# A change to a kernel

A Trainium2 kernel in Tile for eight cores. Each change is traced through the code before it is run; then its result is given, and at the end why.

## The inputs

From the reference program:

~~~python
kernel_name = 'mk_decoder_postln_d1_seqx_r8_08af9e'
~~~

The reference program's inputs, by name, type and shape, before any split over the cores:

~~~text
x: bfloat16 [2, 256, 512]
ctx_4096: bfloat16 [2, 512, 512]
L0_attn_A_log: bfloat16 [512, 16]
L0_attn_D: bfloat16 [512]
L0_attn_x_proj_w: bfloat16 [48, 512]
L0_attn_dt_proj_w: bfloat16 [512, 16]
L0_attn_dt_proj_b: bfloat16 [512]
L0_xattn_Wq: bfloat16 [512, 4096]
L0_xattn_Wk: bfloat16 [512, 1024]
L0_xattn_Wv: bfloat16 [512, 1024]
L0_xattn_Wo: bfloat16 [4096, 512]
L0_xattn_q_norm_w: bfloat16 [128]
L0_xattn_k_norm_w: bfloat16 [128]
L0_ffn_W_gate: bfloat16 [512, 8]
L0_ffn_b_gate: bfloat16 [8]
L0_ffn_W_e: bfloat16 [8, 512, 512]
L0_ffn_b_e: bfloat16 [8, 512]
~~~

## The kernel

This version passes the check below. Lines that stand in the diff are not repeated here, as marked.

~~~python
from concourse import mybir
import concourse.bass as bass
BF = mybir.dt.bfloat16
FH = mybir.dt.float16
F32 = mybir.dt.float32
U32 = mybir.dt.uint32
I32 = mybir.dt.int32
ET = mybir.EngineType
ACT = mybir.ActivationFunctionType
ALU = mybir.AluOpType
RG = [list(range(8))]
def input_shard_spec():
    quad = ("core_b", "hbm")
    return {
        "x": ("core_a", None, None),
        "ctx_4096": ("core_a", None, None),
        "L0_attn_A_log": (quad, None),
        "L0_attn_D": (quad,),
        "L0_attn_dt_proj_w": (quad, None),
        "L0_attn_dt_proj_b": (quad,),
        "L0_xattn_Wq": (None, quad),
        "L0_xattn_Wk": (None, quad),
# ... lines 23 to 89 stand in the diff
        P.memset(mean1b[:], 1.0 / 512)
# ... lines 91 to 99 stand in the diff
        P.affine_select(out=drow[:], in_=drow[:], pattern=[[-32, 4], [0, 128]], compare_op=ALU.is_equal,
                        fill=0.0, base=0, channel_multiplier=1)
        sel = sb([128, 2, 2, 2, 16], FH, "sel")
        P.memset(sel[:], 0.0)
        idv = identh[:].rearrange("p (b r t) -> p b r t", b=2, r=4)
        selv = sb([128, 2, 16], FH, "selv")
        P.tensor_add(selv[:], idv[:, :, 0], idv[:, :, 1])
        P.tensor_add(selv[:], selv[:], idv[:, :, 2])
        for hh in range(2):
# ... lines 109 to 417 stand in the diff
        V.max(top[:], lg[:])
        msk = sb([128, 8], F32, "msk")
        V.tensor_scalar(msk[:], lg[:], top[:, 1:2], 0.5, ALU.is_ge, ALU.mult)
        mj = sb([128, 4], F32, "mj")
# ... lines 422 to 441 stand in the diff
        o = sb([64, 512], BF, "o")
        layer_norm(r_ps, o, "b")
        gat = sb([128, 4, 512], BF, "gat")
        with tc.collective(replica_groups=RG, shared_outs=[gat[:]], sems=1) as cc:
            (recv,) = cc.sems
            cc.remote_dma_broadcast_einops(gat[:], o[:], remote_sem=recv, repeat="R (h t) f -> S (R t) h f",
                                           sizes={"h": 4})
            cc.wait_inc(recv, 16, acquire=[gat[:]])
        SY.dma_start(out=outs[0].rearrange("b (h p) d -> p (b h) d", p=128), in_=gat[:])
~~~

## The check

Each version is built for the chip and then run in the instruction-level simulator with its race detector on. The run must end, and the outputs must be finite and agree with the reference within bounds. A version can fail by a data race, a semaphore race, a deadlock, NaN or inf, wrong values, a read of memory that it has not written, or a refusal by the build. The simulator fills memory that was never written with NaN and refuses most reads of bytes that still belong to an earlier tile. Tile gives a tile its slot at its first write; tiles of one tag take their slots in the order in which the code first writes them, while other ready work may be reordered; a deadlock over slots is found when the kernel is built.

## Change 1, to the kernel above

~~~diff
--- before.py
+++ after.py
@@ -23,67 +23,183 @@
         "L0_xattn_Wv": (None, quad),
         "L0_xattn_Wo": (quad, None),
     }
+BANK = 2048
+LIMIT = 3600.0
 def kernel(tc, ins, outs):
     nc = tc.nc
     V, S, P, T, SY = nc.vector, nc.scalar, nc.gpsimd, nc.tensor, nc.sync
     with tc.sbuf_pool(name="cst", bufs=1) as cst, tc.sbuf_pool(name="wrk", bufs=2) as wrk, \
-            tc.psum_pool(name="psa", bufs=2) as psa, tc.psum_pool(name="psb", bufs=4) as psb:
-        def A2(name, dt=F32):
-            return psa.tile([128, 1024], dt, name=name, tag="a")
-        def B1(name, shape=(128, 512), dt=F32):
-            return psb.tile(list(shape), dt, name=name, tag="b")
-        def sb(shape, dt, name):
-            return cst.tile(list(shape), dt, name=name)
+            tc.psum_pool(name="ps", bufs=1) as ps:
+        def bank(name, first, n=1, shape=(128, 512), dt=F32):
+            return ps.tile(list(shape), dt, name=name, tag="bank%d_%d" % (first, n), bufs=n, offset=first * BANK)
+        def misc(name, shape=(128, 512), dt=F32):
+            return bank(name, 6, 2, shape, dt)
+        def sb(shape, dt, name, tag=None, bufs=1):
+            return cst.tile(list(shape), dt, name=name, tag=tag or name, bufs=bufs)
+        def after(dma, ins_):
+            tc.add_manual_dep(dma.ins, ins_.ins.name,
+                              mybir.DependencyInfo(mybir.DependencyClass.Sync, mybir.DependencyReason.DATA),
+                              reason="load order")
         S.preload_act_table_set("natural_log_exp_and_others")
         pid = V.partition_id()
         x_sb = sb([128, 2, 512], BF, "x_sb")
-        SY.dma_start(out=x_sb[:], in_=ins["x"][0].rearrange("(t p) d -> p t d", p=128))
+        for t in range(2):
+            SY.dma_start(out=x_sb[:, t], in_=ins["x"][0, t * 128:(t + 1) * 128, :])
+        dtw = sb([128, 16], BF, "dtw")
+        SY.dma_start(out=dtw[:], in_=ins["L0_attn_dt_proj_w"][:, :])
         xpw = sb([48, 512], BF, "xpw")
-        S.dma_start(out=xpw[:], in_=ins["L0_attn_x_proj_w"][:, :])
-        dtw = sb([128, 17], BF, "dtw")
-        S.dma_start(out=dtw[:, 0:16], in_=ins["L0_attn_dt_proj_w"][:, :])
-        S.dma_start(out=dtw[:, 16:17], in_=ins["L0_attn_dt_proj_b"][:].unsqueeze(1))
+        SY.dma_start(out=xpw[:], in_=ins["L0_attn_x_proj_w"][:, :])
         alog = sb([128, 16], BF, "alog")
-        S.dma_start(out=alog[:], in_=ins["L0_attn_A_log"][:, :])
+        SY.dma_start(out=alog[:], in_=ins["L0_attn_A_log"][:, :])
+        dtb = sb([1, 128], BF, "dtb")
+        SY.dma_start(out=dtb[:], in_=ins["L0_attn_dt_proj_b"][:].unsqueeze(0))
         dvec = sb([128, 1], BF, "dvec")
-        S.dma_start(out=dvec[:], in_=ins["L0_attn_D"][:].unsqueeze(1))
+        SY.dma_start(out=dvec[:], in_=ins["L0_attn_D"][:].unsqueeze(1))
+        qnw = sb([128, 1], BF, "qnw")
+        SY.dma_start(out=qnw[:], in_=ins["L0_xattn_q_norm_w"][:].unsqueeze(1))
+        knw = sb([128, 1], BF, "knw")
+        SY.dma_start(out=knw[:], in_=ins["L0_xattn_k_norm_w"][:].unsqueeze(1))
         ctx = sb([128, 4, 512], BF, "ctx")
         SY.dma_start(out=ctx[:], in_=ins["ctx_4096"][0].rearrange("(t p) d -> p t d", p=128))
         wk = sb([128, 4, 256], BF, "wk")
         SY.dma_start(out=wk[:], in_=ins["L0_xattn_Wk"].rearrange("(k p) c -> p k c", p=128))
         wv = sb([128, 4, 256], BF, "wv")
         SY.dma_start(out=wv[:], in_=ins["L0_xattn_Wv"].rearrange("(k p) c -> p k c", p=128))
-        qnw = sb([128, 1], BF, "qnw")
-        SY.dma_start(out=qnw[:], in_=ins["L0_xattn_q_norm_w"][:].unsqueeze(1))
-        knw = sb([128, 1], BF, "knw")
-        SY.dma_start(out=knw[:], in_=ins["L0_xattn_k_norm_w"][:].unsqueeze(1))
         wq = sb([128, 4, 1024], BF, "wq")
         SY.dma_start(out=wq[:], in_=ins["L0_xattn_Wq"].rearrange("(k p) c -> p k c", p=128))
         wo = sb([128, 8, 512], BF, "wo")
-        SY.dma_start(out=wo[:], in_=ins["L0_xattn_Wo"].rearrange("(h p) c -> p h c", p=128))
         wg = sb([128, 4, 8], BF, "wg")
-        SY.dma_start(out=wg[:], in_=ins["L0_ffn_W_gate"].rearrange("(k p) e -> p k e", p=128))
         bg = sb([1, 8], BF, "bg")
-        SY.dma_start(out=bg[:], in_=ins["L0_ffn_b_gate"][:].unsqueeze(0))
-        be = sb([1, 8, 512], BF, "be")
-        SY.dma_start(out=be[:], in_=ins["L0_ffn_b_e"][:, :].unsqueeze(0))
+        be = sb([8, 512], BF, "be")
         we = sb([128, 8, 4, 512], BF, "we")
         ident = sb([128, 128], BF, "ident")
         P.memset(ident[:], 1.0)
         P.affine_select(out=ident[:], in_=ident[:], pattern=[[-1, 128]], compare_op=ALU.is_equal,
                         fill=0.0, base=0, channel_multiplier=1)
+        e1 = sb([128, 128, 16], FH, "e1")
+        for c in range(4):
+            P.tensor_copy(e1[:, c * 32:(c + 1) * 32, :],
+                          ident[:, c * 32:(c + 1) * 32].unsqueeze(2).to_broadcast([128, 32, 16]))
+        onesb = sb([128, 256], BF, "onesb")
+        V.memset(onesb[:], 1.0)
         identh = sb([128, 128], FH, "identh")
-        P.tensor_copy(identh[:], ident[:])
-        identq = sb([128, 128], FH, "identq")
-        P.tensor_scalar_mul(identq[:], ident[:], 0.25)
+        V.tensor_copy(identh[:], ident[:])
+        eps5 = sb([128, 1], F32, "eps5")
+        V.memset(eps5[:], 1e-5)
+        eps6 = sb([128, 1], F32, "eps6")
+        V.memset(eps6[:], 1e-6)
         fold = sb([128, 256], FH, "fold")
         P.memset(fold[:], 1.0)
         P.affine_select(out=fold[:], in_=fold[:], pattern=[[-16, 256]], compare_op=ALU.is_ge,
                         fill=0.0, base=2048, channel_multiplier=1)
         P.affine_select(out=fold[:], in_=fold[:], pattern=[[16, 256]], compare_op=ALU.is_ge,
                         fill=0.0, base=15 - 2048, channel_multiplier=-1)
-        onesb = sb([128, 128], BF, "onesb")
-        P.memset(onesb[:], 1.0)
+        xT_ps = bank("xT_ps", 0, 1, (128, 4, 256), BF)
+        xT = sb([128, 4, 256], BF, "xT")
+        for t in range(2):
+            for k in range(4):
+                T.transpose(xT_ps[:, k, t * 128:(t + 1) * 128], x_sb[:, t, k * 128:(k + 1) * 128], ident[:])
+        V.tensor_copy(xT[:, 0:2], xT_ps[:, 0:2])
+        S.copy(xT[:, 2:4], xT_ps[:, 2:4])
+        dtwT_ps = bank("dtwT_ps", 2, 1, (16, 128), BF)
+        T.transpose(dtwT_ps[:], dtw[:], ident[:])
+        dtwT = sb([16, 128], BF, "dtwT")
+        S.copy(dtwT[:], dtwT_ps[:])
+        w2_ps = bank("w2_ps", 3, 1, (128, 4, 128))
+        for k in range(4):
+            T.matmul(w2_ps[:, k, :], lhsT=xpw[0:16, k * 128:(k + 1) * 128], rhs=dtwT[:], start=True, stop=True)
+        w2 = sb([128, 4, 128], FH, "w2")
+        S.copy(w2[:], w2_ps[:])
+        wp_ps = bank("wp_ps", 1, 1, (128, 4, 48), BF)
+        for k in range(4):
+            T.transpose(wp_ps[:, k, :], xpw[:, k * 128:(k + 1) * 128], ident[0:48, 0:48])
+        z_ps = bank("z_ps", 5, 1, (128, 256))
+        T.matmul(z_ps[:], lhsT=dtb[:], rhs=onesb[0:1, :], start=True, stop=False)
+        for k in range(4):
+            T.matmul(z_ps[:], lhsT=w2[:, k, :], rhs=xT[:, k, :], start=False, stop=k == 3)
+        za = sb([128, 256], F32, "za")
+        S.activation(za[:], z_ps[:], ACT.Abs)
+        S.activation(za[:], za[:], ACT.Exp, scale=-1.0)
+        S.activation(za[:], za[:], ACT.Ln, bias=1.0)
+        dt = sb([128, 256], FH, "dt")
+        V.scalar_tensor_tensor(dt[:], z_ps[:], 0.0, za[:], ALU.max, ALU.add)
+        xo = sb([128, 256], BF, "xo")
+        V.tensor_copy(xo[:], xT[:, bass.ds(pid % 4, 1), :].rearrange("p a f -> p (a f)"))
+        u = sb([128, 256], FH, "u")
+        V.tensor_tensor(u[:], dt[:], xo[:], ALU.mult)
+        wB = sb([128, 4, 8, 16], BF, "wB")
+        V.tensor_copy(wB[:], wp_ps[:, :, 16:32].unsqueeze(2).to_broadcast([128, 4, 8, 16]))
+        wC = sb([128, 4, 8, 16], BF, "wC")
+        V.tensor_copy(wC[:], wp_ps[:, :, 32:48].unsqueeze(2).to_broadcast([128, 4, 8, 16]))
+        amat = sb([128, 16], F32, "amat")
+        S.activation(amat[:], alog[:], ACT.Exp)
+        amh = sb([128, 16], FH, "amh")
+        V.tensor_scalar_mul(amh[:], amat[:], -1.0)
+        ea = sb([128, 128, 16], FH, "ea")
+        for c in range(4):
+            V.tensor_tensor(ea[:, c * 32:(c + 1) * 32, :],
+                            identh[:, c * 32:(c + 1) * 32].unsqueeze(2).to_broadcast([128, 32, 16]),
+                            amh[:].unsqueeze(1).to_broadcast([128, 32, 16]), ALU.mult)
+        bc_ps = bank("bc_ps", 4, 1, (128, 2, 256))
+        for i, w in enumerate((wB, wC)):
+            for k in range(4):
+                T.matmul(bc_ps[:, i, :], lhsT=w[:, k].rearrange("p a b -> p (a b)"), rhs=xT[:, k, :],
+                         start=k == 0, stop=k == 3)
+        bcs = sb([128, 2, 256], FH, "bcs")
+        S.copy(bcs[:], bc_ps[:])
+        d1 = sb([128, 1], F32, "d1")
+        V.tensor_scalar_add(d1[:], dvec[:], 1.0)
+        sg, gates = [], []
+        prev = None
+        for hf in range(2):
+            tsl = slice(hf * 128, hf * 128 + 128)
+            y_ps = bank("y_ps", 4, 1, (128, 128))
+            cur = []
+            for c in range(2):
+                da_ps = ps.tile([128, 1024], F32, name="da_ps", tag="da", bufs=1, offset=0)
+                ub_ps = ps.tile([128, 1024], F32, name="ub_ps", tag="ub", bufs=1, offset=2 * BANK)
+                for q in range(8):
+                    g = c * 8 + q
+                    T.matmul(da_ps[:, q * 128:(q + 1) * 128],
+                             lhsT=ea[:, g * 8:(g + 1) * 8, :].rearrange("p a b -> p (a b)"), rhs=dt[:, tsl],
+                             start=True, stop=True)
+                for q in range(8):
+                    g = c * 8 + q
+                    T.matmul(ub_ps[:, q * 128:(q + 1) * 128],
+                             lhsT=e1[:, g * 8:(g + 1) * 8, :].rearrange("p a b -> p (a b)"), rhs=u[:, tsl],
+                             start=True, stop=True)
+                da = sb([128, 8, 130], F32, "da%d%d" % (hf, c), "da%d" % c)
+                P.memset(da[:, :, 0:2], 0.0)
+                S.activation(da[:, :, 2:130], da_ps[:].rearrange("p (a b) -> p a b", a=8), ACT.Exp)
+                ub = sb([128, 8, 130], FH, "ub%d%d" % (hf, c))
+                if prev is None:
+                    P.memset(ub[:, :, 0:2], 0.0)
+                else:
+                    P.memset(ub[:, :, 0:1], 0.0)
+                    P.tensor_copy(ub[:, :, 1:2], prev[c][:, :, 129:130])
+                us = wrk.tile([128, 8, 128], FH, name="us")
+                S.copy(us[:].rearrange("p a b -> p (a b)"), ub_ps[:])
+                eng = V if (hf == 0 and c == 0) else P
+                eng.tensor_tensor(ub[:, :, 2:130], us[:], bcs[:, 0:1, tsl].to_broadcast([128, 8, 128]), ALU.mult)
+                h = sb([128, 8, 130], FH, "h%d%d" % (hf, c))
+                V.tensor_tensor_scan(h[:].rearrange("p a b -> p (a b)"), da[:].rearrange("p a b -> p (a b)"),
+                                     ub[:].rearrange("p a b -> p (a b)"), 0.0, ALU.mult, ALU.add)
+                hc = wrk.tile([128, 8, 128], FH, name="hc")
+                V.tensor_tensor(hc[:], h[:, :, 2:130], bcs[:, 1:2, tsl].to_broadcast([128, 8, 128]), ALU.mult)
+                for q in range(8):
+                    g = c * 8 + q
+                    T.matmul(y_ps[:], lhsT=fold[:, 128 - g * 8:256 - g * 8], rhs=hc[:, q, :],
+                             start=g == 0, stop=g == 15)
+                cur.append(h)
+            prev = cur
+            s_own = sb([128, 128], FH, "s_own%d" % hf)
+            V.scalar_tensor_tensor(s_own[:], xo[:, tsl], d1[:], y_ps[:], ALU.mult, ALU.add)
+            g1 = sb([128, 8, 128], FH, "sg%d" % hf)
+            with tc.collective(replica_groups=RG, shared_outs=[g1[:]], sems=1) as cc:
+                (recv,) = cc.sems
+                cc.remote_dma_broadcast_einops(g1[:], s_own[:], remote_sem=recv, repeat="R p f -> S p R f")
+                cc.wait_inc(recv, 16, acquire=[g1[:]])
+            sg.append(g1)
         mean1 = sb([128, 128], FH, "mean1")
         P.memset(mean1[:], 1.0 / 512)
         mean1b = sb([128, 128], BF, "mean1b")
@@ -91,9 +207,13 @@
         qcol = sb([128, 15], BF, "qcol")
         P.memset(qcol[:], 0.0)
         P.memset(qcol[:, 7:8], 1.0 / 128)
-        qrow = sb([8, 8, 128], FH, "qrow")
+        qrow = sb([4, 4, 128], FH, "qrow")
         P.memset(qrow[:], 1.0)
-        P.affine_select(out=qrow[:], in_=qrow[:], pattern=[[-1, 8], [0, 128]], compare_op=ALU.is_equal,
+        P.affine_select(out=qrow[:], in_=qrow[:], pattern=[[-1, 4], [0, 128]], compare_op=ALU.is_equal,
+                        fill=0.0, base=0, channel_multiplier=1)
+        erow = sb([8, 4, 2, 64], BF, "erow")
+        P.memset(erow[:], 1.0)
+        P.affine_select(out=erow[:], in_=erow[:], pattern=[[-2, 4], [-1, 2], [0, 64]], compare_op=ALU.is_equal,
                         fill=0.0, base=0, channel_multiplier=1)
         drow = sb([128, 4, 128], BF, "drow")
         P.memset(drow[:], 1.0)
@@ -109,309 +229,250 @@
             P.tensor_add(sel[:, hh, :, hh, :], selv[:], idv[:, :, 3])
         stk = sb([128, 64], FH, "stk")
         P.tensor_add(stk[:], identh[:, 0:64], identh[:, 64:128])
-        eps5 = sb([128, 1], F32, "eps5")
-        P.memset(eps5[:], 1e-5)
-        eps6 = sb([128, 1], F32, "eps6")
-        P.memset(eps6[:], 1e-6)
-        xT_ps = B1("xT_ps", (128, 4, 256), BF)
-        for t in range(2):
-            for k in range(4):
-                T.transpose(xT_ps[:, k, t * 128:(t + 1) * 128], x_sb[:, t, k * 128:(k + 1) * 128], ident[:])
-        xT = sb([128, 4, 256], BF, "xT")
-        V.tensor_copy(xT[:], xT_ps[:])
-        xo = sb([128, 256], BF, "xo")
-        V.tensor_copy(xo[:], xT[:, bass.ds(pid % 4, 1), :].rearrange("p a f -> p (a f)"))
-        wp_ps = B1("wp_ps", (128, 4, 48), BF)
-        for k in range(4):
-            T.transpose(wp_ps[:, k, :], xpw[:, k * 128:(k + 1) * 128], ident[0:48, 0:48])
-        wdt = sb([128, 4, 16], BF, "wdt")
-        S.copy(wdt[:], wp_ps[:, :, 0:16])
-        wB = sb([128, 4, 8, 16], BF, "wB")
-        V.tensor_copy(wB[:], wp_ps[:, :, 16:32].unsqueeze(2).to_broadcast([128, 4, 8, 16]))
-        wC = sb([128, 4, 8, 16], BF, "wC")
-        V.tensor_copy(wC[:], wp_ps[:, :, 32:48].unsqueeze(2).to_broadcast([128, 4, 8, 16]))
-        dtwT_ps = B1("dtwT_ps", (17, 128), BF)
-        T.transpose(dtwT_ps[:], dtw[:], ident[:])
-        dtwT = sb([17, 128], BF, "dtwT")
-        S.copy(dtwT[:], dtwT_ps[:])
-        din_ps = B1("din_ps", (16, 256))
-        for k in range(4):
-            T.matmul(din_ps[:], lhsT=wdt[:, k, :], rhs=xT[:, k, :], start=k == 0, stop=k == 3)
-        din = sb([17, 256], FH, "din")
-        P.memset(din[:], 1.0)
-        V.tensor_copy(din[0:16, :], din_ps[:])
-        z_ps = B1("z_ps", (128, 256))
-        T.matmul(z_ps[:], lhsT=dtwT[:], rhs=din[:], start=True, stop=True)
-        amat = sb([128, 16], F32, "amat")
-        S.activation(amat[:], alog[:], ACT.Exp)
-        ea = sb([128, 128, 16], FH, "ea")
-        V.scalar_tensor_tensor(ea[:], ident[:].unsqueeze(2).to_broadcast([128, 128, 16]), -1.0,
-                               amat[:].unsqueeze(1).to_broadcast([128, 128, 16]), ALU.mult, ALU.mult)
-        e1 = sb([128, 128, 16], FH, "e1")
-        V.tensor_copy(e1[:], ident[:].unsqueeze(2).to_broadcast([128, 128, 16]))
-        bc_ps = B1("bc_ps", (128, 2, 256))
-        for i, w in enumerate((wB, wC)):
-            for k in range(4):
-                T.matmul(bc_ps[:, i, :], lhsT=w[:, k].rearrange("p a b -> p (a b)"), rhs=xT[:, k, :],
-                         start=k == 0, stop=k == 3)
-        bcs = sb([128, 2, 256], FH, "bcs")
-        S.copy(bcs[:], bc_ps[:])
-        za = sb([128, 256], F32, "za")
-        S.activation(za[:], z_ps[:], ACT.Abs)
-        S.activation(za[:], za[:], ACT.Exp, scale=-1.0)
-        S.activation(za[:], za[:], ACT.Ln, bias=1.0)
-        dt = sb([128, 256], FH, "dt")
-        V.scalar_tensor_tensor(dt[:], z_ps[:], 0.0, za[:], ALU.max, ALU.add)
-        u = sb([128, 256], FH, "u")
-        V.tensor_tensor(u[:], dt[:], xo[:], ALU.mult)
-        y_ps = B1("y_ps", (128, 256))
-        for c in range(4):
-            da_ps = A2("da_ps")
-            ub_ps = A2("ub_ps")
-            for q in range(4):
-                g = c * 4 + q
-                sl = slice(q * 256, (q + 1) * 256)
-                T.matmul(da_ps[:, sl], lhsT=ea[:, g * 8:(g + 1) * 8, :].rearrange("p a b -> p (a b)"), rhs=dt[:],
-                         start=True, stop=True)
-                T.matmul(ub_ps[:, sl], lhsT=e1[:, g * 8:(g + 1) * 8, :].rearrange("p a b -> p (a b)"), rhs=u[:],
-                         start=True, stop=True)
-            da = wrk.tile([128, 4, 256], F32, name="da")
-            S.activation(da[:].rearrange("p a b -> p (a b)"), da_ps[:], ACT.Exp)
-            P.memset(da[:, :, 0:1], 0.0)
-            ub = wrk.tile([128, 4, 256], FH, name="ub")
-            S.copy(ub[:].rearrange("p a b -> p (a b)"), ub_ps[:])
-            V.tensor_tensor(ub[:], ub[:], bcs[:, 0:1, :].to_broadcast([128, 4, 256]), ALU.mult)
-            h = wrk.tile([128, 4, 256], FH, name="h")
-            V.tensor_tensor_scan(h[:].rearrange("p a b -> p (a b)"), da[:].rearrange("p a b -> p (a b)"),
-                                 ub[:].rearrange("p a b -> p (a b)"), 0.0, ALU.mult, ALU.add)
-            hc = wrk.tile([128, 4, 256], FH, name="hc")
-            V.tensor_tensor(hc[:], h[:], bcs[:, 1:2, :].to_broadcast([128, 4, 256]), ALU.mult)
-            for q in range(4):
-                g = c * 4 + q
-                T.matmul(y_ps[:], lhsT=fold[:, 128 - g * 8:256 - g * 8], rhs=hc[:, q, :],
-                         start=g == 0, stop=g == 15)
-        d1 = sb([128, 1], F32, "d1")
-        V.tensor_scalar_add(d1[:], dvec[:], 1.0)
-        s_own = sb([128, 256], FH, "s_own")
-        V.scalar_tensor_tensor(s_own[:], xo[:], d1[:], y_ps[:], ALU.mult, ALU.add)
-        sg = sb([128, 8, 256], FH, "sg")
-        with tc.collective(replica_groups=RG, shared_outs=[sg[:]], sems=1) as cc:
-            (recv,) = cc.sems
-            cc.remote_dma_broadcast_einops(sg[:], s_own[:], remote_sem=recv, repeat="R p f -> S p R f")
-            cc.wait_inc(recv, 16, acquire=[sg[:]])
+        wqk = sb([128, 1], F32, "wqk")
+        P.tensor_tensor(wqk[:], qnw[:], knw[:], ALU.mult)
+        wsq = sb([128, 1], F32, "wsq")
+        P.tensor_tensor(wsq[:], wqk[:], wqk[:], ALU.mult)
+        P.tensor_scalar_mul(wqk[:], wqk[:], 128 ** -0.5)
+        identf = sb([128, 128], F32, "identf")
+        P.tensor_copy(identf[:], ident[:])
+        wb = sb([128, 128], F32, "wb")
+        P.tensor_copy(wb[:], wsq[:].to_broadcast([128, 128]))
+        wm_ps = misc("wm_ps", (128, 128))
+        T.matmul(wm_ps[:], lhsT=wb[:], rhs=identf[:], start=True, stop=True)
+        wm = sb([128, 1], F32, "wm")
+        V.reduce_max(wm[:], wm_ps[:], axis=mybir.AxisListType.X)
+        gate = sb([128, 1], F32, "gate")
+        V.tensor_scalar(gate[:], wm[:], LIMIT / 128, None, ALU.is_le)
+        unsafe = sb([1, 1], I32, "unsafe")
+        V.tensor_scalar(unsafe[:], wm[0:1, :], LIMIT / 128, None, ALU.is_gt)
+        uns = nc.values_load(unsafe[:], engines=(ET.PE, ET.Activation, ET.DVE), min_val=0, max_val=1)
         cT = sb([128, 4, 512], BF, "cT")
         for k in range(4):
-            cT_ps = B1("cT_ps", (128, 512), BF)
+            cT_ps = misc("cT_ps", (128, 512), BF)
             for t in range(4):
                 T.transpose(cT_ps[:, t * 128:(t + 1) * 128], ctx[:, t, k * 128:(k + 1) * 128], ident[:])
-            V.tensor_copy(cT[:, k, :], cT_ps[:])
-        wqk = sb([128, 1], F32, "wqk")
-        V.tensor_scalar(wqk[:], qnw[:], knw[:], 128 ** -0.5, ALU.mult, ALU.mult)
+            S.copy(cT[:, k, :], cT_ps[:])
         kT = sb([128, 2, 768], FH, "kT")
         ksq = sb([128, 2, 768], BF, "ksq")
         vv = sb([128, 6, 256], BF, "vv")
-        def keys_values(src, nt, off):
-            n = nt * 128
-            for j in range(2):
-                k_ps = B1("k_ps")
-                for k in range(4):
-                    T.matmul(k_ps[:, 0:n], lhsT=wk[:, k, j * 128:(j + 1) * 128], rhs=src[:, k, :],
-                             start=k == 0, stop=k == 3)
-                S.activation(ksq[:, j, off:off + n], k_ps[:, 0:n], ACT.Square)
+        rk = sb([128, 2, 6], F32, "rk")
+        def keys(src, j, off, n, on_v):
+            k_ps = misc("k_ps")
+            for k in range(4):
+                T.matmul(k_ps[:, 0:n], lhsT=wk[:, k, j * 128:(j + 1) * 128], rhs=src[:, k, :],
+                         start=k == 0, stop=k == 3)
+            S.activation(ksq[:, j, off:off + n], k_ps[:, 0:n], ACT.Square)
+            if on_v:
                 V.tensor_scalar_mul(kT[:, j, off:off + n], k_ps[:, 0:n], wqk[:])
-            for t in range(nt):
-                v_ps = B1("v_ps", (128, 256))
-                for k in range(4):
-                    T.matmul(v_ps[:], lhsT=src[:, k, t * 128:(t + 1) * 128], rhs=wv[:, k, :],
-                             start=k == 0, stop=k == 3)
-                V.tensor_copy(vv[:, off // 128 + t, :], v_ps[:])
-        def key_norms(i0, i1, name):
+            else:
+                S.mul(kT[:, j, off:off + n], k_ps[:, 0:n], wqk[:])
+        def key_norms(i0, i1):
             n = i1 - i0
-            ks = psb.tile([128, 2, n], F32, name="ks_" + name, tag="b")
+            ks = misc("ks_ps", (128, 2, n))
             for j in range(2):
                 for i in range(i0, i1):
                     T.matmul(ks[:, j, i - i0:i - i0 + 1], lhsT=ksq[:, j, i * 128:(i + 1) * 128],
                              rhs=qcol[:, 7:8], start=True, stop=True)
-            r = sb([128, 2, n], F32, "rk_" + name)
+            r = wrk.tile([128, 2, n], F32, name="rk_t")
             S.activation(r[:], ks[:], ACT.Ln, bias=eps6[:])
             S.activation(r[:], r[:], ACT.Exp, scale=-0.5)
-            return r
-        w2 = sb([128, 1], F32, "w2")
-        V.tensor_scalar(w2[:], wqk[:], wqk[:], 128.0 * 128.0, ALU.mult, ALU.mult)
-        w2b = sb([128, 128], F32, "w2b")
-        V.tensor_copy(w2b[:], w2[:].to_broadcast([128, 128]))
-        w2_ps = B1("w2_ps", (128, 128))
-        identf = sb([128, 128], F32, "identf")
-        P.tensor_copy(identf[:], ident[:])
-        T.matmul(w2_ps[:], lhsT=w2b[:], rhs=identf[:], start=True, stop=True)
-        wm = sb([128, 1], F32, "wm")
-        V.reduce_max(wm[:], w2_ps[:], axis=mybir.AxisListType.X)
-        gate = sb([128, 1], F32, "gate")
-        V.tensor_scalar(gate[:], wm[:], 3600.0, None, ALU.is_le)
-        unsafe = sb([1, 1], I32, "unsafe")
-        V.tensor_scalar(unsafe[:], wm[0:1, :], 3600.0, None, ALU.is_gt)
-        uns = nc.values_load(unsafe[:], engines=(ET.PE, ET.Activation, ET.DVE), min_val=0, max_val=1)
-        keys_values(cT, 4, 0)
-        rk_c = key_norms(0, 4, "c")
-        V.tensor_scalar_mul(rk_c[:], rk_c[:], gate[:])
-        s4 = sb([128, 4, 256], FH, "s4")
-        V.tensor_copy(s4[:], sg[:, bass.ds((pid // 4) * 4, 4), :])
-        ssq = sb([128, 4, 256], BF, "ssq")
-        S.activation(ssq[:], s4[:], ACT.Square)
-        st_ps = B1("st_ps", (128, 2, 256))
-        for k in range(4):
-            T.matmul(st_ps[:, 0, :], lhsT=mean1[:], rhs=s4[:, k, :], start=k == 0, stop=k == 3)
-        for k in range(4):
-            T.matmul(st_ps[:, 1, :], lhsT=mean1b[:], rhs=ssq[:, k, :], start=k == 0, stop=k == 3)
-        mu = sb([128, 256], F32, "mu")
-        S.copy(mu[:], st_ps[:, 0, :])
-        var = sb([128, 256], F32, "var")
-        V.tensor_tensor(var[:], mu[:], mu[:], ALU.mult)
-        V.tensor_tensor(var[:], st_ps[:, 1, :], var[:], ALU.subtract)
-        V.tensor_scalar_max(var[:], var[:], 0.0)
-        rs = sb([128, 256], F32, "rs")
-        S.activation(rs[:], var[:], ACT.Ln, bias=eps5[:])
-        S.activation(rs[:], rs[:], ACT.Exp, scale=-0.5)
-        xc = sb([128, 4, 256], F32, "xc")
-        V.tensor_tensor(xc[:], s4[:], mu[:].unsqueeze(1).to_broadcast([128, 4, 256]), ALU.subtract)
-        x1 = sb([128, 4, 256], FH, "x1")
-        V.tensor_tensor(x1[:], xc[:], rs[:].unsqueeze(1).to_broadcast([128, 4, 256]), ALU.mult)
-        qs = sb([128, 8, 256], FH, "qs")
-        qsq = sb([128, 8, 256], BF, "qsq")
-        for i in range(4):
-            q_ps = B1("q_ps", (128, 2, 256))
-            for hh in range(2):
-                for k in range(4):
-                    T.matmul(q_ps[:, hh, :], lhsT=wq[:, k, (2 * i + hh) * 128:(2 * i + hh + 1) * 128],
-                             rhs=x1[:, k, :], start=k == 0, stop=k == 3)
-            S.activation(qsq[:, 2 * i:2 * i + 2, :], q_ps[:], ACT.Square)
-            V.tensor_copy(qs[:, 2 * i:2 * i + 2, :], q_ps[:])
-        qn_ps = B1("qn_ps", (8, 256))
-        for hq in range(8):
-            T.matmul(qn_ps[:], lhsT=qcol[:, 7 - hq:15 - hq], rhs=qsq[:, hq, :], start=hq == 0, stop=hq == 7)
-        qn = sb([8, 256], F32, "qn")
-        S.activation(qn[:], qn_ps[:], ACT.Ln, bias=eps6[0:8, :])
-        rq = sb([8, 256], FH, "rq")
-        S.activation(rq[:], qn[:], ACT.Exp, scale=-0.5)
-        qh = sb([128, 8, 256], FH, "qh")
-        for i in range(4):
-            rq_ps = B1("rq_ps", (128, 2, 256))
-            for hh in range(2):
-                T.matmul(rq_ps[:, hh, :], lhsT=qrow[:, 2 * i + hh, :], rhs=rq[:], start=True, stop=True)
-            V.tensor_tensor(qh[:, 2 * i:2 * i + 2, :], qs[:, 2 * i:2 * i + 2, :], rq_ps[:], ALU.mult)
-        keys_values(x1, 2, 512)
-        rk_l = key_norms(4, 6, "l")
-        V.tensor_scalar_mul(rk_l[:], rk_l[:], gate[:])
-        oT = sb([128, 8, 256], FH, "oT")
+            P.tensor_scalar_mul(rk[:, :, i0:i1], r[:], gate[:])
         for j in range(2):
-            o_ps = [B1("o_ps"), B1("o_ps")]
-            den = B1("den", (128, 256))
-            for i in range(6):
-                s_ps = A2("s_ps")
-                for hf in range(2):
-                    T.matmul(s_ps[:, hf * 512:(hf + 1) * 512], lhsT=kT[:, j, i * 128:(i + 1) * 128],
-                             rhs=qh[:, 4 * j + 2 * hf:4 * j + 2 * hf + 2, :].rearrange("p a b -> p (a b)"),
-                             start=True, stop=True)
-                pt = wrk.tile([128, 1024], BF, name="pt", bufs=3)
-                sc = rk_c[:, j, i:i + 1] if i < 4 else rk_l[:, j, i - 4:i - 3]
-                S.activation(pt[:], s_ps[:], ACT.Exp, scale=sc)
-                for hf in range(2):
-                    T.matmul(o_ps[hf][:], lhsT=vv[:, i, j * 128:(j + 1) * 128], rhs=pt[:, hf * 512:(hf + 1) * 512],
+            keys(cT, j, 0, 512, False)
+        key_norms(0, 4)
+        for t in range(4):
+            v_ps = misc("v_ps", (128, 256))
+            for k in range(4):
+                T.matmul(v_ps[:], lhsT=cT[:, k, t * 128:(t + 1) * 128], rhs=wv[:, k, :], start=k == 0, stop=k == 3)
+            S.copy(vv[:, t, :], v_ps[:])
+        own = sb([128, 4, 2, 2, 16], FH, "own")
+        qh = sb([128, 2, 2, 4, 128], FH, "qh")
+        def post(hf):
+            s4 = sb([128, 4, 128], FH, "s4_%d" % hf)
+            cp = V.tensor_copy(s4[:], sg[hf][:, bass.ds((pid // 4) * 4, 4), :])
+            ssq = wrk.tile([128, 4, 128], BF, name="ssq")
+            V.tensor_tensor(ssq[:], s4[:], s4[:], ALU.mult)
+            st_ps = misc("st_ps", (128, 2, 128))
+            for k in range(4):
+                T.matmul(st_ps[:, 0, :], lhsT=mean1[:], rhs=s4[:, k, :], start=k == 0, stop=k == 3)
+            for k in range(4):
+                T.matmul(st_ps[:, 1, :], lhsT=mean1b[:], rhs=ssq[:, k, :], start=k == 0, stop=k == 3)
+            mu = wrk.tile([128, 128], FH, name="mu")
+            S.copy(mu[:], st_ps[:, 0, :])
+            m2 = wrk.tile([128, 128], F32, name="m2")
+            S.activation(m2[:], st_ps[:, 0, :], ACT.Square)
+            xc = wrk.tile([128, 4, 128], FH, name="xc")
+            V.tensor_tensor(xc[:], s4[:], mu[:].unsqueeze(1).to_broadcast([128, 4, 128]), ALU.subtract)
+            var = wrk.tile([128, 128], F32, name="var")
+            V.tensor_tensor(var[:], st_ps[:, 1, :], m2[:], ALU.subtract)
+            V.tensor_scalar_max(var[:], var[:], 0.0)
+            S.activation(var[:], var[:], ACT.Ln, bias=eps5[:])
+            rs = wrk.tile([128, 128], FH, name="rs")
+            S.activation(rs[:], var[:], ACT.Exp, scale=-0.5)
+            x1 = sb([128, 4, 128], FH, "x1_%d" % hf)
+            V.tensor_tensor(x1[:], xc[:], rs[:].unsqueeze(1).to_broadcast([128, 4, 128]), ALU.mult)
+            for j in range(2):
+                q_ps = misc("q_ps", (128, 4, 128))
+                for hh in range(4):
+                    for k in range(4):
+                        T.matmul(q_ps[:, hh, :], lhsT=wq[:, k, (4 * j + hh) * 128:(4 * j + hh + 1) * 128],
+                                 rhs=x1[:, k, :], start=k == 0, stop=k == 3)
+                qsq = wrk.tile([128, 4, 128], BF, name="qsq")
+                S.activation(qsq[:], q_ps[:], ACT.Square)
+                qs = wrk.tile([128, 4, 128], FH, name="qs")
+                V.tensor_copy(qs[:], q_ps[:])
+                qn_ps = misc("qn_ps", (4, 128))
+                for hh in range(4):
+                    T.matmul(qn_ps[:], lhsT=qcol[:, 7 - hh:11 - hh], rhs=qsq[:, hh, :], start=hh == 0, stop=hh == 3)
+                qn = wrk.tile([4, 128], F32, name="qn")
+                S.activation(qn[:], qn_ps[:], ACT.Ln, bias=eps6[0:4, :])
+                rq = wrk.tile([4, 128], FH, name="rq")
+                S.activation(rq[:], qn[:], ACT.Exp, scale=-0.5)
+                rq_ps = misc("rq_ps", (128, 4, 128))
+                for hh in range(4):
+                    T.matmul(rq_ps[:, hh, :], lhsT=qrow[:, hh, :], rhs=rq[:], start=True, stop=True)
+                V.tensor_tensor(qh[:, hf, j], qs[:], rq_ps[:], ALU.mult)
+            for j in range(2):
+                keys(x1, j, 512 + hf * 128, 128, True)
+            key_norms(4 + hf, 5 + hf)
+            v_ps = misc("v_ps", (128, 256))
+            for k in range(4):
+                T.matmul(v_ps[:], lhsT=x1[:, k, :], rhs=wv[:, k, :], start=k == 0, stop=k == 3)
+            V.tensor_copy(vv[:, 4 + hf, :], v_ps[:])
+            sv = sg[hf][:].rearrange("p (b k) t -> p k b t", b=2)
+            P.tensor_copy(own[:, :, :, hf, :], sv[:, :, :, bass.ds(P.partition_id() * 16, 16)])
+            return cp
+        oT = sb([128, 2, 8, 128], FH, "oT")
+        acc = {}
+        def attend(hf, j, tiles):
+            if (hf, j) not in acc:
+                acc[hf, j] = (bank("o_ps", 2, 2), bank("den", 4, 2, (128, 128)))
+            o_ps, den = acc[hf, j]
+            for i in tiles:
+                s_ps = bank("s_ps", 0, 2)
+                T.matmul(s_ps[:], lhsT=kT[:, j, i * 128:(i + 1) * 128],
+                         rhs=qh[:, hf, j].rearrange("p a b -> p (a b)"), start=True, stop=True)
+                pt = wrk.tile([128, 512], BF, name="pt", bufs=4)
+                S.activation(pt[:], s_ps[:], ACT.Exp, scale=rk[:, j, i:i + 1])
+                T.matmul(o_ps[:], lhsT=vv[:, i, j * 128:(j + 1) * 128], rhs=pt[:], start=i == 0, stop=i == 5)
+                for hh in range(4):
+                    T.matmul(den[32 * hh:32 * hh + 32, :], lhsT=onesb[:, 0:32], rhs=pt[:, hh * 128:(hh + 1) * 128],
                              start=i == 0, stop=i == 5)
-                for hh in range(4):
-                    T.matmul(den[32 * hh:32 * hh + 32, :], lhsT=onesb[:, 0:32], rhs=pt[:, hh * 256:(hh + 1) * 256],
-                             start=i == 0, stop=i == 5)
-            rd = wrk.tile([128, 256], F32, name="rd")
+        def finish(hf, j):
+            o_ps, den = acc[hf, j]
+            ou = wrk.tile([128, 512], F32, name="ou", tag="us")
+            V.tensor_copy(ou[:], o_ps[:])
+            rd = wrk.tile([128, 128], F32, name="rd")
             V.reciprocal(rd[:], den[:])
-            rhi = wrk.tile([128, 256], BF, name="rhi")
+            rhi = wrk.tile([128, 128], BF, name="rhi")
             V.tensor_copy(rhi[:], rd[:])
-            rlo = wrk.tile([128, 256], BF, name="rlo")
+            rlo = wrk.tile([128, 128], BF, name="rlo")
             V.tensor_tensor(rlo[:], rd[:], rhi[:], ALU.subtract)
-            rb_ps = A2("rb_ps")
+            rb_ps = misc("rb_ps")
             for hh in range(4):
-                T.matmul(rb_ps[:, hh * 256:(hh + 1) * 256], lhsT=drow[:, hh, :], rhs=rhi[:], start=True, stop=False)
-                T.matmul(rb_ps[:, hh * 256:(hh + 1) * 256], lhsT=drow[:, hh, :], rhs=rlo[:], start=False, stop=True)
-            rb = wrk.tile([128, 1024], F32, name="rb")
-            S.copy(rb[:], rb_ps[:])
-            for hf in range(2):
-                V.tensor_tensor(oT[:, 4 * j + 2 * hf:4 * j + 2 * hf + 2, :].rearrange("p a b -> p (a b)"),
-                                o_ps[hf][:], rb[:, hf * 512:(hf + 1) * 512], ALU.mult)
+                T.matmul(rb_ps[:, hh * 128:(hh + 1) * 128], lhsT=drow[:, hh, :], rhs=rhi[:], start=True, stop=False)
+                T.matmul(rb_ps[:, hh * 128:(hh + 1) * 128], lhsT=drow[:, hh, :], rhs=rlo[:], start=False, stop=True)
+            V.tensor_tensor(oT[:, hf, 4 * j:4 * j + 4, :].rearrange("p a b -> p (a b)"), ou[:], rb_ps[:], ALU.mult)
+        part = sb([128, 2, 512], FH, "part")
+        def project(hf, on_v):
+            w_ps = misc("w_ps")
+            for hq in range(8):
+                T.matmul(w_ps[:], lhsT=oT[:, hf, hq, :], rhs=wo[:, hq, :], start=hq == 0, stop=hq == 7)
+            if on_v:
+                V.tensor_copy(part[:, hf, :], w_ps[:])
+            else:
+                S.copy(part[:, hf, :], w_ps[:])
+        cp0 = post(0)
+        for j in range(2):
+            attend(0, j, range(0, 5))
+        cp1 = post(1)
+        for j in range(2):
+            attend(0, j, range(5, 6))
+            finish(0, j)
+        for j in range(2):
+            attend(1, j, range(0, 6))
+            finish(1, j)
+        project(0, True)
+        project(1, False)
+        def later(dma, dep):
+            after(dma, dep)
+        later(SY.dma_start(out=wo[:], in_=ins["L0_xattn_Wo"].rearrange("(h p) c -> p h c", p=128)), cp0)
+        for e in range(8):
+            later(SY.dma_start(out=we[:, e], in_=ins["L0_ffn_W_e"][e].rearrange("(k p) h -> p k h", p=128)), cp1)
+        later(SY.dma_start(out=wg[:], in_=ins["L0_ffn_W_gate"].rearrange("(k p) e -> p k e", p=128)), cp0)
+        later(SY.dma_start(out=bg[:], in_=ins["L0_ffn_b_gate"][:].unsqueeze(0)), cp0)
+        later(SY.dma_start(out=be[:], in_=ins["L0_ffn_b_e"][:, :]), cp0)
         with tc.If(uns > 0):
             for j in range(2):
-                rkb = wrk.tile([128, 768], F32, name="rkb", bufs=1)
-                kk_ps = A2("kk_ps")
+                rkb = sb([128, 768], F32, "rkb%d" % j, "ea")
                 for a, b in ((0, 512), (512, 768)):
-                    T.matmul(kk_ps[:, a:b], lhsT=mean1b[:], rhs=ksq[:, j, a:b], start=True, stop=True)
-                S.activation(rkb[:], kk_ps[:, 0:768], ACT.Ln, scale=4.0, bias=eps6[:])
+                    kk_ps = misc("kk_ps")
+                    T.matmul(kk_ps[:, 0:b - a], lhsT=mean1b[:], rhs=ksq[:, j, a:b], start=True, stop=True)
+                    S.activation(rkb[:, a:b], kk_ps[:, 0:b - a], ACT.Ln, scale=4.0, bias=eps6[:])
                 S.activation(rkb[:], rkb[:], ACT.Exp, scale=-0.5)
-                kh = wrk.tile([128, 768], FH, name="kh", bufs=1)
+                kh = sb([128, 768], FH, "kh%d" % j, "xT")
                 V.tensor_tensor(kh[:], kT[:, j, :], rkb[:], ALU.mult)
-                for hq in range(4 * j, 4 * j + 4):
+                for hq in range(4):
                     for t in range(2):
-                        f_ps = A2("fs_ps")
+                        f_ps = ps.tile([128, 1024], F32, name="fs_ps", tag="da", bufs=1, offset=0)
                         for a, b in ((0, 512), (512, 768)):
-                            T.matmul(f_ps[:, a:b], lhsT=qh[:, hq, t * 128:(t + 1) * 128], rhs=kh[:, a:b],
-                                     start=True, stop=True)
+                            T.matmul(f_ps[:, a:b], lhsT=qh[:, t, j, hq, :], rhs=kh[:, a:b], start=True, stop=True)
                         nm = wrk.tile([128, 1], F32, name="nm")
                         V.reduce_max(nm[:], f_ps[:, 0:768], axis=mybir.AxisListType.X, negate=True)
-                        pq = wrk.tile([128, 768], F32, name="pq", bufs=1)
+                        pq = sb([128, 768], F32, "pq%d%d%d" % (j, hq, t), "e1")
                         dn = wrk.tile([128, 1], F32, name="dn")
                         S.activation(pq[:], f_ps[:, 0:768], ACT.Exp, bias=nm[:], accum_out=dn[:])
                         V.reciprocal(dn[:], dn[:])
-                        pb = wrk.tile([128, 768], BF, name="pb", bufs=1)
+                        pb = sb([128, 768], BF, "pb%d%d%d" % (j, hq, t), "x_sb")
                         V.tensor_scalar_mul(pb[:], pq[:], dn[:])
-                        pT_ps = B1("pT_ps", (128, 768), BF)
+                        pT_ps = misc("pT_ps", (128, 768), BF)
                         for i in range(6):
                             T.transpose(pT_ps[:, i * 128:(i + 1) * 128], pb[:, i * 128:(i + 1) * 128], ident[:])
-                        pT = wrk.tile([128, 768], BF, name="pT", bufs=1)
+                        pT = sb([128, 768], BF, "pT%d%d%d" % (j, hq, t), "da0")
                         V.tensor_copy(pT[:], pT_ps[:])
-                        fo_ps = B1("fo_ps", (128, 128))
+                        fo_ps = misc("fo_ps", (128, 128))
                         for i in range(6):
                             T.matmul(fo_ps[:], lhsT=vv[:, i, j * 128:(j + 1) * 128], rhs=pT[:, i * 128:(i + 1) * 128],
                                      start=i == 0, stop=i == 5)
-                        V.tensor_copy(oT[:, hq, t * 128:(t + 1) * 128], fo_ps[:])
-        part = sb([128, 2, 512], FH, "part")
-        for t in range(2):
-            w_ps = B1("w_ps")
-            for hq in range(8):
-                T.matmul(w_ps[:], lhsT=oT[:, hq, t * 128:(t + 1) * 128], rhs=wo[:, hq, :], start=hq == 0, stop=False)
-            for k in range(4):
-                T.matmul(w_ps[:, k * 128:(k + 1) * 128], lhsT=x1[:, k, t * 128:(t + 1) * 128], rhs=identq[:],
-                         start=False, stop=k == 3)
-            if t == 0:
-                V.tensor_copy(part[:, t, :], w_ps[:])
-            else:
-                S.copy(part[:, t, :], w_ps[:])
+                        V.tensor_copy(oT[:, t, 4 * j + hq, :], fo_ps[:])
+            project(0, True)
+            project(1, False)
         rec = sb([128, 2, 512], FH, "rec")
         with tc.collective(replica_groups=RG, shared_outs=[rec[:]], sems=1) as cc:
             (recv,) = cc.sems
             cc.remote_dma_broadcast_einops(rec[:], part[:], remote_sem=recv, rearrange="R (S t) h f -> S (R t) h f")
             cc.wait_inc(recv, 16, acquire=[rec[:]])
-        for e in range(8):
-            SY.dma_start(out=we[:, e], in_=ins["L0_ffn_W_e"][e].rearrange("(k p) h -> p k h", p=128))
-        def layer_norm(ps, out, name):
+        def layer_norm(src, out, name):
             st = sb([64, 6], F32, "st_" + name)
-            V.bn_stats(st[:], ps[:])
+            V.bn_stats(st[:], src[:])
             mv = sb([64, 2], F32, "mv_" + name)
             V.bn_aggr(mv[:], st[:])
             r = sb([64, 1], F32, "r_" + name)
             S.activation(r[:], mv[:, 1:2], ACT.Ln, bias=eps5[0:64, :])
             S.activation(r[:], r[:], ACT.Exp, scale=-0.5)
-            V.tensor_scalar(out[:], ps[:], mv[:, 0:1], r[:], ALU.subtract, ALU.mult)
-        t_ps = B1("t_ps", (64, 512))
+            V.tensor_scalar(out[:], src[:], mv[:, 0:1], r[:], ALU.subtract, ALU.mult)
+        xr_ps = bank("xr_ps", 4, 1, (64, 512), FH)
+        for k in range(4):
+            T.transpose(xr_ps[:, k * 128:(k + 1) * 128], own[:, k].rearrange("p a b c -> p (a b c)"), identh[:])
+        xr = sb([64, 512], FH, "xr")
+        layer_norm(xr_ps, xr, "r")
+        t_ps = bank("t_ps", 5, 1, (64, 512))
+        T.matmul(t_ps[:], lhsT=identh[0:64, 0:64], rhs=xr[:], start=True, stop=False)
         for t in range(2):
-            T.matmul(t_ps[:], lhsT=sel[:, t].rearrange("p a b c -> p (a b c)"), rhs=rec[:, t, :], start=t == 0, stop=t == 1)
+            T.matmul(t_ps[:], lhsT=sel[:, t].rearrange("p a b c -> p (a b c)"), rhs=rec[:, t, :],
+                     start=False, stop=t == 1)
         x2 = sb([64, 512], FH, "x2")
         layer_norm(t_ps, x2, "a")
-        x2T_ps = B1("x2T_ps", (128, 4, 64), FH)
+        x2T_ps = misc("x2T_ps", (128, 4, 64), FH)
         for k in range(4):
             T.transpose(x2T_ps[:, k, :], x2[:, k * 128:(k + 1) * 128], identh[0:64, 0:64])
         x2T = sb([128, 4, 2, 64], FH, "x2T")
         V.tensor_copy(x2T[:], x2T_ps[:].unsqueeze(2).to_broadcast([128, 4, 2, 64]))
-        lg_ps = B1("lg_ps", (128, 8))
+        lg_ps = misc("lg_ps", (128, 8))
         for k in range(4):
             T.matmul(lg_ps[:], lhsT=x2T[:, k].rearrange("p a b -> p (a b)"), rhs=wg[:, k, :], start=k == 0, stop=False)
-        T.matmul(lg_ps[:], lhsT=onesb[0:1, :], rhs=bg[:], start=False, stop=True)
+        T.matmul(lg_ps[:], lhsT=onesb[0:1, 0:128], rhs=bg[:], start=False, stop=True)
         lg = sb([128, 8], F32, "lg")
         V.tensor_copy(lg[:], lg_ps[:])
         top = sb([128, 8], F32, "top")
@@ -422,20 +483,19 @@
         V.tensor_copy(mj[0:64, :], msk[0:64, 0:8:2])
         V.tensor_copy(mj[64:128, :], msk[64:128, 1:8:2])
         fa = sb([128, 4, 512], FH, "fa")
+        f_ps = [bank("f_ps%d" % j, j) for j in range(4)]
         for j in range(4):
-            f_ps = B1("f_ps")
-            for c in range(2):
-                T.matmul(f_ps[64 * c:64 * c + 64, :], lhsT=onesb[0:1, 0:64], rhs=be[:, 2 * j + c, :],
-                         start=True, stop=False)
+            T.matmul(f_ps[j][:], lhsT=erow[:, j].rearrange("p a b -> p (a b)"), rhs=be[:], start=True, stop=False)
+        for j in range(4):
             for k in range(4):
                 for c in range(2):
-                    T.matmul(f_ps[64 * c:64 * c + 64, :], lhsT=x2T[:, k, c, :], rhs=we[:, 2 * j + c, k, :],
+                    T.matmul(f_ps[j][64 * c:64 * c + 64, :], lhsT=x2T[:, k, c, :], rhs=we[:, 2 * j + c, k, :],
                              start=False, stop=k == 3)
             if j % 2:
-                V.tensor_scalar(fa[:, j, :], f_ps[:], 0.0, mj[:, j:j + 1], ALU.max, ALU.mult)
+                V.tensor_scalar(fa[:, j, :], f_ps[j][:], 0.0, mj[:, j:j + 1], ALU.max, ALU.mult)
             else:
-                S.activation(fa[:, j, :], f_ps[:], ACT.Relu, scale=mj[:, j:j + 1])
-        r_ps = B1("r_ps", (64, 512))
+                S.activation(fa[:, j, :], f_ps[j][:], ACT.Relu, scale=mj[:, j:j + 1])
+        r_ps = misc("r_ps", (64, 512))
         T.matmul(r_ps[:], lhsT=identh[0:64, 0:64], rhs=x2[:], start=True, stop=False)
         for j in range(4):
             T.matmul(r_ps[:], lhsT=stk[:], rhs=fa[:, j, :], start=False, stop=j == 3)
~~~

### Trace

1. The diff in order.
 - Pools: `psa`/`psb` give way to one `ps` pool with fixed offsets. `bank(name, first, n)` uses tag `bankF_N`, and `misc` is banks 6 and 7. `sb` gains `tag`, and `after` adds a manual Sync edge.
 - Loads: `x_sb` is split in two and the small loads move to `SY`. `dtb` becomes its own [1,128] tile and `be` becomes [8,512]. The early loads of `wo`, `wg`, `bg` and `be` are removed.
 - Constants: `e1` is built on `P`, `onesb` widens to 256, and `eps5`/`eps6` move up.
 - Scan: projections are folded into `w2`. There are two time halves with two chunks each, in tags `da` (banks 0-1) and `ub` (banks 2-3), with padded 130-wide rows and carry `prev`. Each half has its own collective into `sg0`/`sg1`.
 - `qrow` becomes [4,4,128], and `erow` is new.
 - Attention: `post`, `attend`, `finish` and `project` are new. The loads of `wo`, `we`, `wg`, `bg` and `be` follow through `later`.
 - Fallback: its tiles reuse tags `ea`, `xT`, `e1`, `x_sb` and `da0`, and it projects again.
 - Tail: `own` is normalised to `xr` and enters `t_ps`. `f_ps` becomes four banks, biased by `erow`.

2. PSUM sizes. `da_ps` is 1024 fp32 = 4096 bytes at offset 0, so banks 0-1. `ub_ps` at 2*2048 takes banks 2-3. `y_ps` is in bank 4, `z_ps` in 5, `misc` in 6 and 7. Each matmul writes 128 columns: q=0 ends at byte 512, q=3 at 2048, q=4 starts bank 1 and q=7 ends at 4096. No output crosses a bank.

3. Do open accumulation groups clear each other's bits? The Trainium skill's PSUM page says a first matmul clears the bits of its bank on the quadrants that it writes. In `q_ps` the four `hh` groups close one after another, and finished data stays. `y_ps` is one group, g=0 to 15, alone in bank 4. `den` writes quadrants 0, 32, 64 and 96, so its four open groups lie in different quadrants. `f_ps[j]` opens once over 128 partitions, then both halves accumulate. These close.

4. Can the slots of the attention block jam? `attend(0, 0)` and `attend(0, 1)` take `o_ps` in banks 2 and 3 and `den` in 4 and 5, and hold them over `post(1)`. `post` uses only `misc`, and each of its tiles is read out by its own block: `q_ps` by `qsq` and `qs`, `qn_ps` by `qn`, `rq_ps` by `qh`. `finish(0, j)` reads `o_ps` and `den` out before `attend(1, j)` takes new ones. Banks 0-1 rotate through `s_ps`, released by the `pt` activation. No cycle appears. How the pool orders tiles of different tags at one offset is not in the printed lines.

5. Is the scan right at its seams? Row length is 130. Columns 0 and 1 of `da` are 0, so the state resets at each row. At hf=0, `ub[:, :, 0:2]` is 0. At hf=1, column 1 takes `prev[c][:, :, 129:130]`, the last state of the same chunk, and column 2 starts with the real decay. `h00` to `h11` have separate names, so the carry source survives. The seam holds.

6. Who writes the attention constants before use? `rk[:, :, 0:4]` comes from `key_norms(0, 4)`, and columns 4 and 5 from `post(0)` and `post(1)`. `attend(0, j, range(0, 5))` reads columns 0 to 4 after `post(0)`; `range(5, 6)` follows `post(1)`. `kT`, `vv` and `qh` follow the same order.

7. Are the engine operands legal? `P.tensor_scalar_mul(rk..., r[:], gate[:])` and `P.tensor_tensor(wqk...)` touch SBUF only, while PSUM is read by `V` and `S`. `ou` is 512*4 = 2048 bytes and `us` is 8*128*2 = 2048, so the shared tag fits. `pq` needs 3072 bytes in the 4096 of `e1`, and `kh` needs 1536 in the 2048 of `xT`. These fit.

8. Who writes `wo` before its first read? The declaration `wo = sb([128, 8, 512], BF, "wo")` remains, but the line below it that loaded `L0_xattn_Wo` is a minus line. The first reader is in `project`: `T.matmul(w_ps[:], lhsT=oT[:, hf, hq, :], rhs=wo[:, hq, :], ...)`. The calls stand as `project(0, True)` and `project(1, False)`, and only then comes `later(SY.dma_start(out=wo[:], ...), cp0)`.

9. Could the manual edge place the load ahead of those matmuls? `after(dma, ins_)` is called with the DMA and `cp0`, the copy of `s4_0`. It names no project matmul, and it runs between the load and `cp0`. Tile tracks dependencies from accesses in the order they are traced. The matmuls come first as readers, so the later DMA is a write after a read and must follow them. Nothing makes a read depend on a later write.

10. First trip: hf=0, hq=0 reads `wo[:, 0, :]`, 512 bf16 per partition, with no writer. A middle trip, hq=4, reads `wo[:, 4, :]`, and the last, hf=1, hq=7, reads `wo[:, 7, :]`; both are equally unwritten. The tile has not had its first write, so it has no data and, by the slot rule, no slot of its own yet. Any bytes reached are unwritten or another tile's.

11. Does the fallback hide this? The second pair of `project` calls sits inside `tc.If(uns > 0)` and follows the load, but the first pair runs unconditionally and already reads `wo`. When `uns` is 0, `part` is also sent from that first result.

12. Are the sibling loads hit too? `wg` and `bg` are first read at `lg_ps`, `be` at the `erow` matmul and `we` in the `f_ps` loop. All of these come after the `later` lines, so they are written first. Only `wo` is out of order.

13. Weighing: the scan seam, accumulation bits and tag sizes close. The unresolved offset question is only possible trouble, while the read of `wo` before any write is certain on every schedule. NaN in `part` would be a consequence of that read. The forecast is a read of never-written memory, met at the first `project` matmul.

Verdict before the run: it reads memory that it has not written, or goes out of bounds (chance of passing: 3 in 100).

### Result

The version read memory that it had not written, or went out of bounds.

~~~text
concourse.bass_interp.WorkerFailure: Worker process crashed during simulation: 1 (exit code 1), 2 (exit code 1), 3 (exit code 1), 4 (exit code 1), 5 (exit code 1), 6 (exit code 1), 7 (exit code 1), 8 (exit code 1)
Worker 1 raised RuntimeError: Attempt to read data for sbuf tensor wo_131 (id: 18) accessed memory that's uninitialized
(The other workers' errors are in this exception's `raised`, and on stderr.)
~~~

## Trying a fix

Step 8 found it: `wo_131` in the message is the tile `wo`, read by the first `project` before its only load. The load has to be traced ahead of `project(0, True)`, yet after `cp0` exists. Moving it and `later` up those two lines supplies both.

~~~diff
--- before.py
+++ after.py
@@ -394,9 +394,9 @@
             attend(1, j, range(0, 6))
             finish(1, j)
-        project(0, True)
-        project(1, False)
         def later(dma, dep):
             after(dma, dep)
         later(SY.dma_start(out=wo[:], in_=ins["L0_xattn_Wo"].rearrange("(h p) c -> p h c", p=128)), cp0)
+        project(0, True)
+        project(1, False)
         for e in range(8):
             later(SY.dma_start(out=we[:, e], in_=ins["L0_ffn_W_e"][e].rearrange("(k p) h -> p k h", p=128)), cp1)
~~~

The DMA now writes all of `wo` before either `project` reads it, so both calls depend on the load. Its manual edge goes back to `cp0`, which precedes it and does not need `wo`, so no cycle arises. Sizes and counts stay as they were. The remaining risk is a second fault in the tail, which the crash hid: the `xr` residual, the `f_ps` banks or the later collectives. Their layouts and order trace correctly. Chance of passing: 85 in 100.

The patched version passed the check.

The pass confirms that the failure came from the place of the `wo` load alone; the patched version was not run on a chip. The patch cures the fault: both `project` calls now depend on the load. It adds no manual edge and gives up no part of the change. The load could also stand anywhere between `cp0 = post(0)` and the first `project`, for instance right after `cp1 = post(1)`.

## Why change 1 failed

Dependencies follow the order in which the code touches a tile: a read waits for the writes traced above it, not for one traced below it, and a manual edge does not turn a later write into an earlier one. The rule comes from the code order and is borne out by both runs. Before the change the `wo` load stood directly under the tile's declaration, ahead of every reader.

A chip would be harmed too: the matmuls would multiply whatever bytes SBUF holds, and `part` built from them is sent to all cores whenever `uns` is 0 (not run).

The trace in hindsight. The forecast was right, and for the right cause. Steps 8 and 9 decided it and hold, and step 11 properly excluded the fallback as a cover. Step 4 left open how tiles of different tags at one offset are ordered. Of tiles placed by offset that overlap, Tile keeps the first writes in program order, each waiting for the last use of the tiles written earlier on its bytes. The patched version passes with the same pools, which agrees with that for the simulator. Step 12's siblings needed no move: the patched version leaves their loads in place and passes.

To carry over. When a change moves a load further down to delay it, find the first line that reads the tile and check that the load still stands above it; a manual edge from the load to another instruction does not order it before its readers.
